# Clearing only the slot-table rows that the scatter can leave unwritten, with a runtime index list, in place of clearing the whole table

A Trainium2 kernel in raw Bass, reviewed for correctness before it was run.

## The reference

~~~python
import numpy as np
import jax
import jax.numpy as jnp
def _softmax(x, axis=-1):
    return jax.nn.softmax(x, axis=axis)
def _gelu(x):
    return jax.nn.gelu(x, approximate=True)
def _silu(x):
    return jax.nn.silu(x)
def _sigmoid(x):
    return jax.nn.sigmoid(x)
def _layernorm(x, axis=-1, eps=1e-05):
    m = jnp.mean(x, axis=axis, keepdims=True)
    v = jnp.var(x, axis=axis, keepdims=True)
    return (x - m) / jnp.sqrt(v + eps)
def _scatter_add(tgt, idx, src, axis=0):
    return tgt.at[idx].add(src)
def _segment_sum(src, seg, n):
    return jax.ops.segment_sum(src, seg, n)
kernel_name = 'mk_gnn_resnorm_d2_gnn_r32_40d893'
def setup_inputs(seed: int=0):
    np.random.seed(seed)
    _w = jnp.asarray
    def _rec_inputs():
        import jax
        import jax.numpy as jnp
        _gk = jax.random.key(seed)
        x = -0.0003713 + 1 * jax.random.normal(jax.random.fold_in(_gk, 1), (3125, 128), jnp.float32)
        src = jax.random.randint(jax.random.fold_in(_gk, 2), (100000,), 0, 3125, jnp.int32)
        dst = jnp.minimum((3125 * jax.random.uniform(jax.random.fold_in(_gk, 3), (100000,)) ** 2.0).astype(jnp.int32), 99999)
        _o = jnp.argsort(dst, stable=True)
        src = src[_o]
        dst = dst[_o]
        edge_attr_64 = -5.16925e-05 + 1.00005 * jax.random.normal(jax.random.fold_in(_gk, 11), (100000, 64), jnp.float32)
        edge_type_8 = jax.random.randint(jax.random.fold_in(_gk, 13), (100000,), 0, 8, jnp.int32)
        return (x, src, dst, edge_attr_64, edge_type_8)
    x, src, dst, edge_attr_64, edge_type_8 = _rec_inputs()
    def _L0_gnn_setup():
        import jax, jax.numpy as jnp
        import numpy as np
        N_NODES = 3125
        N_EDGES = 50000
        IN_CH = 128
        OUT_CH = 128
        EDGE_DIM = 64
        key = jax.random.key(seed)
        ks = jax.random.split(key, 7)
        x = jax.random.normal(ks[0], (N_NODES, IN_CH), dtype=jnp.float32)
        edge_index = jax.random.randint(ks[1], (2, N_EDGES), 0, N_NODES, dtype=jnp.int64)
        edge_attr = jax.random.normal(ks[2], (N_EDGES, EDGE_DIM), dtype=jnp.float32)
        lim1 = 1.0 / np.sqrt(IN_CH)
        W_lin = jax.random.uniform(ks[3], (IN_CH, OUT_CH), minval=-lim1, maxval=lim1, dtype=jnp.float32)
        b_lin = jax.random.uniform(ks[4], (OUT_CH,), minval=-lim1, maxval=lim1, dtype=jnp.float32)
        lim2 = 1.0 / np.sqrt(EDGE_DIM)
        W_edge = jax.random.uniform(ks[5], (EDGE_DIM, OUT_CH), minval=-lim2, maxval=lim2, dtype=jnp.float32)
        b_edge = jax.random.uniform(ks[6], (OUT_CH,), minval=-lim2, maxval=lim2, dtype=jnp.float32)
        return {'x': x, 'edge_index': edge_index, 'edge_attr': edge_attr, 'W_lin': W_lin, 'b_lin': b_lin, 'W_edge': W_edge, 'b_edge': b_edge}
    _L0_gnn_all = _L0_gnn_setup()
    _L0_gnn_in = {k: v for k, v in _L0_gnn_all.items() if k in ('W_lin', 'b_lin', 'W_edge', 'b_edge')}
    del _L0_gnn_all
    def _L1_gnn_setup():
        import jax, jax.numpy as jnp
        import numpy as np
        N = 3125
        E = 18750
        R = 8
        F = 128
        H = 128
        def rgcn_conv(x, src, dst, etype, W, root, bias):
            n, r = (x.shape[0], W.shape[0])
            msg = x[src]
            seg = dst * r + etype
            sums = jax.ops.segment_sum(msg, seg, num_segments=n * r)
            cnt = jax.ops.segment_sum(jnp.ones((src.shape[0],), dtype=x.dtype), seg, num_segments=n * r)
            h = (sums / jnp.maximum(cnt, 1.0)[:, None]).reshape(n, r, -1)
            return jnp.einsum('nrf,rfo->no', h, W) + x @ root + bias
        key = jax.random.key(seed)
        ks = jax.random.split(key, 12)
        s = 0.05
        x = jax.random.normal(ks[0], (N, F), dtype=jnp.float32)
        edge_index = jax.random.randint(ks[1], (2, E), 0, N, dtype=jnp.int64)
        edge_type = jnp.sort(jax.random.randint(ks[2], (E,), 0, R, dtype=jnp.int64))
        return {'x': x, 'edge_index': edge_index, 'edge_type': edge_type, 'W1': jax.random.normal(ks[3], (R, F, H), dtype=jnp.float32) * s, 'root1': jax.random.normal(ks[4], (F, H), dtype=jnp.float32) * s, 'b1': jax.random.normal(ks[5], (H,), dtype=jnp.float32) * s, 'W2': jax.random.normal(ks[6], (R, H, H), dtype=jnp.float32) * s, 'root2': jax.random.normal(ks[7], (H, H), dtype=jnp.float32) * s, 'b2': jax.random.normal(ks[8], (H,), dtype=jnp.float32) * s, 'W3': jax.random.normal(ks[9], (R, H, H), dtype=jnp.float32) * s, 'root3': jax.random.normal(ks[10], (H, H), dtype=jnp.float32) * s, 'b3': jax.random.normal(ks[11], (H,), dtype=jnp.float32) * s}
    _L1_gnn_all = _L1_gnn_setup()
    _L1_gnn_in = {k: v for k, v in _L1_gnn_all.items() if k in ('W1', 'root1', 'b1', 'W2', 'root2', 'b2', 'W3', 'root3', 'b3')}
    del _L1_gnn_all
    return {'x': x, 'src': src, 'dst': dst, 'edge_attr_64': edge_attr_64, 'edge_type_8': edge_type_8, 'L0_gnn_W_lin': _L0_gnn_in['W_lin'], 'L0_gnn_b_lin': _L0_gnn_in['b_lin'], 'L0_gnn_W_edge': _L0_gnn_in['W_edge'], 'L0_gnn_b_edge': _L0_gnn_in['b_edge'], 'L1_gnn_W1': _L1_gnn_in['W1'], 'L1_gnn_root1': _L1_gnn_in['root1'], 'L1_gnn_b1': _L1_gnn_in['b1'], 'L1_gnn_W2': _L1_gnn_in['W2'], 'L1_gnn_root2': _L1_gnn_in['root2'], 'L1_gnn_b2': _L1_gnn_in['b2'], 'L1_gnn_W3': _L1_gnn_in['W3'], 'L1_gnn_root3': _L1_gnn_in['root3'], 'L1_gnn_b3': _L1_gnn_in['b3']}
def reference(x, src, dst, edge_attr_64, edge_type_8, L0_gnn_W_lin, L0_gnn_b_lin, L0_gnn_W_edge, L0_gnn_b_edge, L1_gnn_W1, L1_gnn_root1, L1_gnn_b1, L1_gnn_W2, L1_gnn_root2, L1_gnn_b2, L1_gnn_W3, L1_gnn_root3, L1_gnn_b3):
    import jax
    import jax.numpy as jnp
    def _L0_gnn_ref(x, edge_index, edge_attr, W_lin, b_lin, W_edge, b_edge):
        import jax, jax.numpy as jnp
        import numpy as np
        N_NODES = 3125
        N_EDGES = 50000
        IN_CH = 128
        OUT_CH = 128
        EDGE_DIM = 64
        h = x @ W_lin + b_lin
        row, col = (edge_index[0], edge_index[1])
        x_j = h[col]
        msg = x_j + (edge_attr @ W_edge + b_edge)
        aggr = jax.ops.segment_sum(msg, row, num_segments=h.shape[0])
        return jax.nn.relu(aggr)
    def _L1_gnn_ref(x, edge_index, edge_type, W1, root1, b1, W2, root2, b2, W3, root3, b3):
        import jax, jax.numpy as jnp
        import numpy as np
        N = 3125
        E = 18750
        R = 8
        F = 128
        H = 128
        def rgcn_conv(x, src, dst, etype, W, root, bias):
            n, r = (x.shape[0], W.shape[0])
            msg = x[src]
            seg = dst * r + etype
            sums = jax.ops.segment_sum(msg, seg, num_segments=n * r)
            cnt = jax.ops.segment_sum(jnp.ones((src.shape[0],), dtype=x.dtype), seg, num_segments=n * r)
            h = (sums / jnp.maximum(cnt, 1.0)[:, None]).reshape(n, r, -1)
            return jnp.einsum('nrf,rfo->no', h, W) + x @ root + bias
        src, dst = (edge_index[0], edge_index[1])
        u = jax.nn.relu(rgcn_conv(x, src, dst, edge_type, W1, root1, b1))
        u = jax.nn.relu(rgcn_conv(u, src, dst, edge_type, W2, root2, b2))
        return rgcn_conv(u, src, dst, edge_type, W3, root3, b3)
    edge_index = jnp.stack([src, dst])
    x = _layernorm(x + _L0_gnn_ref(x, edge_index, edge_attr_64, L0_gnn_W_lin, L0_gnn_b_lin, L0_gnn_W_edge, L0_gnn_b_edge), axis=-1)
    x = _layernorm(x + _L1_gnn_ref(x, edge_index, edge_type_8, L1_gnn_W1, L1_gnn_root1, L1_gnn_b1, L1_gnn_W2, L1_gnn_root2, L1_gnn_b2, L1_gnn_W3, L1_gnn_root3, L1_gnn_b3), axis=-1)
    return x
_drawn_inputs = setup_inputs
def setup_inputs(seed=0):
    import zlib
    import numpy as np
    out = dict(_drawn_inputs(seed))
    spreads = {}
    factors = {}
    for name, (base, spread) in spreads.items():
        noise = np.random.default_rng([zlib.crc32(name.encode()), seed]).standard_normal(out[name].shape)
        drawn = base * np.exp(spread * noise) if base else spread * noise
        out[name] = jnp.asarray(drawn.astype(out[name].dtype))
    for name, factor in factors.items():
        out[name] = (out[name] * factor).astype(out[name].dtype)
    return out
~~~

## The kernel before

This version passed the check below.

Parts that the change does not touch are left out, as marked.

~~~python
from contextlib import ExitStack
import concourse.bass as bass
from concourse import mybir
F32 = mybir.dt.float32
F16 = mybir.dt.float16
I32 = mybir.dt.int32
ALU = mybir.AluOpType
ACT = mybir.ActivationFunctionType
AX = mybir.AxisListType
ET = mybir.EngineType
P = 128
D = 128
EA = 64
R = 8
EPS = 1e-5
CH = 8
CLAMPED = "a count of window starts at or before the tile, less one, cannot leave 0..NW-1"
def ds(start, size):
    return bass.ds(start, size)
def gnn_resnorm(nc, x, src, dst, edge_attr, edge_type, W_lin, b_lin, W_edge, b_edge, W1, root1, b1,
                W2, root2, b2, W3, root3, b3, out):
    N = x.shape[0]
    E = src.shape[0]
    NW = -(-N // P)
    LAST = N - (NW - 1) * P
    COLS = -(-E // (P * CH * 2)) * CH * 2
    FULL = E - (P - 1) * COLS
    EC = COLS // CH
    TC = -(-(E // P + NW) // CH)
    TILES = TC * CH
    HT = TILES // 2
    HC = COLS // 2
    SLOTS = TILES * P
    EA1 = EA + 1
    SUM = D + EA1
    META = 3
    PAY = EA + META
    FREE = 4095
    FREE_WIN = FREE >> 7
    CB = 11
    NB = 4
    LEAD = 14
    PACE = COLS * NB // (EC - LEAD) // NB * NB
    assert TC % NB == 1 and EC % 2 == 0 and (EC - LEAD) % NB == 0 and COLS % NB == 0 and NW % 2 == 1
    assert LEAD >= NB and FULL % CH == 0 and 0 < FULL
    assert FREE_WIN >= NW and COLS < 1 << CB and SLOTS >> CB < 64 and (N * R * P) >> CB < 1 << CB and (E + P - 1) < 1 << 24
    ctx = ExitStack()
    with ctx:
        def sb(name, shape, dt=F32):
            return ctx.enter_context(nc.sbuf_tensor(name, shape, dt))
        def sem(name):
            return ctx.enter_context(nc.semaphore(name))
        slot_rows = nc.dram_tensor("slot_rows", [SLOTS + COLS, PAY], F32).ap()
        y_table = [nc.dram_tensor(f"y_table{l}", [NW * P * R, D], F32).ap() for l in range(3)]
        slot_chunks = slot_rows[0:SLOTS, :].rearrange("(i k p) f -> i p k f", p=P, k=CH)
        y_rows = [y.rearrange("(n r) f -> n (r f)", r=R) for y in y_table]
        iota = sb("iota", [P, TILES])
        iota1 = sb("iota1", [P, P])
        iota_h = sb("iota_h", [P, TILES], F16)
        ones = sb("ones", [P, P])
        before = sb("before", [P, P])
        ident = sb("ident", [P, P])
        ident_h = sb("ident_h", [P, P], F16)
        half_h = sb("half_h", [P, P], F16)
        zeros = sb("zeros", [P, CH * PAY])
        eps = sb("eps", [P, 1])
        raw = sb("raw", [P, 3, COLS], I32)
        key = sb("key", [P, COLS], I32)
        key2 = sb("key2", [P, COLS], I32)
        win_h = sb("win_h", [P, COLS], F16)
        in_win = sb("in_win", [P, NW * COLS], F16)
        count_to = sb("count_to", [P, NW * COLS], F16)
        behind = sb("behind", [P, COLS])
        counts = sb("counts", [P, NW])
        tiles_i = sb("tiles_i", [P, NW], I32)
        base_i = sb("base_i", [P, NW], I32)
        tiles_f = sb("tiles_f", [P, NW])
        cum = sb("cum", [P, NW])
        start_tile = sb("start_tile", [P, 2, NW])
        base = sb("base", [P, NW])
        base_lo = sb("base_lo", [P, NW])
        base_hi = sb("base_hi", [P, NW])
        diag = sb("diag", [P, 2, 2, P], F16)
        start_col = sb("start_col", [NW, 1])
        started = sb("started", [NW, TILES])
        tile_win = sb("tile_win", [1, 2, TILES], I32)
        row_of = sb("row_of", [P, COLS], I32)
        meta = sb("meta", [P, COLS * META])
        pos_lo = sb("pos_lo", [P, COLS])
        pos_hi = sb("pos_hi", [P, COLS])
        code_lo = sb("code_lo", [P, COLS])
        code_hi = sb("code_hi", [P, COLS])
        dst_lo = sb("dst_lo", [P, COLS])
        dst_type = sb("dst_type", [P, COLS])
        ea_in = sb("ea_in", [P, 2, CH * EA])
        stage = sb("stage", [P, NB, CH * PAY])
        row_st = sb("row_st", [P, NB, CH], I32)
        slot_code = sb("slot_code", [P, TILES])
        slot_i = sb("slot_i", [P, TILES], I32)
        slot_k = sb("slot_k", [P, TILES], I32)
        slot_row = sb("slot_row", [P, TILES], I32)
        slot_used = sb("slot_used", [P, TILES])
        slot_lo = sb("slot_lo", [P, TILES])
        slot_type = sb("slot_type", [P, TILES])
        slot_w = sb("slot_w", [P, TILES])
        inv_cnt = sb("inv_cnt", [P, NW * R])
        sel_t = sb("sel_t", [P, CH * R])
        sel_tw = sb("sel_tw", [P, CH * R])
        w_sum = sb("w_sum", [P, CH])
        last_slots = sb("last_slots", [P, CH * (D + PAY)])
        idx_st = sb("idx_st", [P, NB, CH], I32)
        stats = sb("stats", [P, NW * 6])
        mv = sb("mv", [P, NW * 2])
# ... lines 114 to 119 left out
        CS = CH * (D + PAY)
# ... lines 121 to 123 left out
        h = late_a[:, 6144:6144 + NW * D]
        sort_h = late_a[:, 4096:4096 + NB * (4 * P + TILES + NW * R) // 2].bitcast(F16)
        cuts = [0]
        for width in (P, 2 * P, TILES, P, NW * R):
            cuts.append(cuts[-1] + NB * width)
        sel_lo, sel_lo_hi, sel_hi, sel_dst, sel_wt = (
            sort_h[:, a:z].rearrange("p (b m) -> p b m", b=NB) for a, z in zip(cuts, cuts[1:]))
        assert 4096 + (NB - 1) * CS <= 9344 and 4096 + cuts[-1] // 2 <= 9344
        sums = late_b[:, 0:NW * SUM]
        rooted = late_b[:, 0:NW * D]
        y_st = late_b[:, NW * D:NW * D + 2 * R * D].rearrange("p (b f) -> p b f", b=2)
        hT = late_b[:, NW * D + 2 * R * D:NW * D + 2 * R * D + 4 * P].rearrange("p (b f) -> p b f", b=2)
        nodes = late_b[:, 5760:5760 + NW * D]
        assert NW * D + 2 * R * D + 4 * P == 5760 and 5760 + NW * D <= NW * COLS // 2
        win_st = late_a[:, 9344:9344 + 2 * SUM].rearrange("p (b f) -> p b f", b=2)
        assert 6144 + NW * D == 9344 and 9344 + 2 * SUM <= NW * COLS // 2
        assert 2 * CH * P == 2048
        w_lin = sb("w_lin", [P, D])
        w_ea = sb("w_ea", [EA1, D])
        b_two = sb("b_two", [EA1, 2, D])
        WR = (R + 1) * D
        w_rel = [meta[:, 0:WR], meta[:, WR:2 * WR],
                 raw[:, :, :].rearrange("p a c -> p (a c)").bitcast(F32)[:, 0:WR]]
        bias = [sb(f"bias{l}", [P, D]) for l in range(3)]
        ps = ctx.enter_context(nc.psum_tensor("ps", [P, 8, 512], F32))
        ps_flat = ps[:, :, :].rearrange("p a b -> p (a b)")
        ACC = -(-NW * D // 512)
        TRN = [ps[:, 4 + half, 0:256].bitcast(F16) for half in range(2)]
        LOOK = ps[:, 6, 0:CH * R]
        assert ACC == 7 and 2 * SUM <= 512 and CH == 8
        names = ("tails_set iota_made zeros_made pool_const src_in dst_in type_in x_in w_in table_cleared "
                 "dve_step mask_made scan_made behind_made half_made rows_made counts_ready offsets_ready term_made term_added "
                 "start_turned started_made windows_made meta_made staged lo_picked codes_made "
                 "hi_picked sort_used slots_made slots_used idx_made sel_made picks_made turned "
                 "turned_copied pair_made tile_added looked looked_used w_step weighted "
                 "bias_made nodes_cleared chunk_begun n_staged h_staged n_turned n_copied n_made n_taken n_stat bn_step sd_made h_made h_turned "
                 "h_copied y_made y_taken_act y_taken_dve l_idx_made l_sel_made l_chunk_used "
                 "summed out_made out_in")
        S = {n: sem(n) for n in names.split()}
        ea_in_sem = [sem(f"ea_loaded{i}") for i in range(2)]
        scattered = [sem(f"scattered{i}") for i in range(NB)]
        slots_in = [sem(f"slots_in{i}") for i in range(NB)]
        gathered = [sem(f"gathered{i}") for i in range(NB)]
        l_gathered = [sem(f"l_gathered{i}") for i in range(2)]
        y_written = [sem(f"y_written{i}") for i in range(2)]
        NCONST = 8
        block = ctx.enter_context(nc.Block())
        def wait_used(eng, semaphore, value):
            if not (isinstance(value, int) and value == 0):
                eng.wait_ge(semaphore, value)
        def in_turns(eng, n, body, turns=2):
# ... lines 175 to 192 left out
        def _(sp):
            def edges(k, v, done):
                for p0, p1, n in ((0, 112, COLS), (112, 127, COLS), (127, 128, FULL)):
                    sp.dma_start(raw[p0:p1, k, 0:n],
                                 v[p0 * COLS:(p1 - 1) * COLS + n].rearrange("(p c) -> p c", c=n)
                                 ).then_inc(done, 16)
            sp.wait_ge(S["tails_set"], 1)
            edges(0, src, S["src_in"])
            edges(1, dst, S["dst_in"])
            edges(2, edge_type, S["type_in"])
            attr_by_col = bass.AP(tensor=edge_attr.tensor, offset=edge_attr.offset,
                                  ap=[[COLS * EA, P], [1, COLS * EA]])
            def load_attr(i, par, parts):
                sp.wait_ge(S["staged"], 3 * i + 3)
                for p0, p1 in parts:
                    sp.dma_start(ea_in[p0:p1, par, :], attr_by_col[p0:p1, ds(i * CH * EA, CH * EA)]
                                 ).then_inc(ea_in_sem[par], 32 // len(parts))
            for i in range(2):
                load_attr(i, i, ((0, P),))
            sp.wait_ge(S["zeros_made"], 1)
            sp.dma_start(slot_rows[0:SLOTS, :].rearrange("(p i) f -> p (i f)", p=P).rearrange(
                "p (i f) -> p i f", f=CH * PAY),
                zeros[:, :].unsqueeze(1).to_broadcast([P, TC, CH * PAY])).then_inc(S["table_cleared"], 16)
            with sp.Fori(1, FULL // CH // 2) as j:
                for par in range(2):
                    load_attr(2 * j + par, par, ((0, P),))
            with sp.Fori(FULL // CH // 2, EC // 2) as j:
                for par in range(2):
                    load_attr(2 * j + par, par, ((0, 112), (112, P - 1)))
            def load_x():
                sp.wait_ge(S["nodes_cleared"], 1)
                sp.dma_start(nodes[:, 0:(NW - 1) * D].rearrange("p (w f) -> p w f", f=D),
                             x[0:(NW - 1) * P, :].rearrange("(w p) f -> p w f", p=P)).then_inc(S["x_in"], 16)
                sp.dma_start(nodes[0:LAST, (NW - 1) * D:NW * D], x[(NW - 1) * P:N, :]).then_inc(S["x_in"], 16)
            def load_weights():
                sp.dma_start(w_lin[:, :], W_lin).then_inc(S["w_in"], 16)
                sp.dma_start(w_ea[0:EA, :], W_edge).then_inc(S["w_in"], 16)
                for i, b in enumerate((b_lin, b_edge)):
                    sp.dma_start(b_two[EA:EA1, i, :], b.rearrange("(a f) -> a f", a=1)).then_inc(S["w_in"], 16)
                for l, (W, root, b) in enumerate(((W1, root1, b1), (W2, root2, b2), (W3, root3, b3))):
                    sp.dma_start(w_rel[l][:, 0:R * D].rearrange("f (r o) -> f r o", r=R),
                                 W.rearrange("r f o -> f r o")).then_inc(S["w_in"], 16)
                    sp.dma_start(w_rel[l][:, R * D:(R + 1) * D], root).then_inc(S["w_in"], 16)
                    sp.dma_start(bias[l][:, :], b.rearrange("(a f) -> a f", a=1).to_broadcast([P, D])
                                 ).then_inc(S["w_in"], 16)
            load_x()
            for b in range(NB):
                sp.wait_ge(scattered[b], 16 * CH * -(-(EC - b) // NB))
            sp.wait_ge(S["sort_used"], COLS + NB)
            def load_slots(i, b, n):
                sp.wait_ge(S["slots_used"], i + 1)
                sp.dma_start(slots[b][:, :, D:D + PAY],
                             slot_chunks[ds(i, 1), :, :, :].squeeze(0)
                             ).then_inc(slots_in[b], 16)
                if isinstance(i, int) and i == NB - 1:
                    load_weights()
            in_turns(sp, TC, load_slots, NB)
            for l in range(3):
                def store_y(w, par, n):
# ... lines 252 to 259 left out
            sp.wait_ge(S["out_in"], 32)
        @block.gpsimd
        def _(pool):
            nc.gpsimd.memset(raw[:, :, FULL:COLS], FREE).then_inc(S["tails_set"], 1)
            nc.gpsimd.iota(iota[:, :], pattern=[[1, TILES]], base=0, channel_multiplier=0,
                           allow_small_or_imprecise_dtypes=True).then_inc(S["iota_made"], 1)
            nc.gpsimd.memset(zeros[:, :], 0.0).then_inc(S["zeros_made"], 1)
            nc.gpsimd.memset(ones[:, :], 1.0).then_inc(S["pool_const"], 1)
            nc.gpsimd.memset(meta[:, :], 1.0).then_inc(S["pool_const"], 1)
            nc.gpsimd.iota(iota_h[:, :], pattern=[[1, TILES]], base=0, channel_multiplier=0,
                           allow_small_or_imprecise_dtypes=True).then_inc(S["pool_const"], 1)
            nc.gpsimd.iota(iota1[:, :], pattern=[[1, P]], base=1, channel_multiplier=0,
                           allow_small_or_imprecise_dtypes=True).then_inc(S["pool_const"], 1)
            pool.wait_ge(S["pool_const"], 4)
            nc.gpsimd.affine_select(out=ident[:, :], in_=ones[:, :], compare_op=ALU.is_equal, fill=0.0, base=0,
                                    pattern=[[1, P]], channel_multiplier=-1).then_inc(S["pool_const"], 1)
            nc.gpsimd.affine_select(out=ident_h[:, :], in_=ones[:, :], compare_op=ALU.is_equal, fill=0.0,
                                    base=0, pattern=[[1, P]], channel_multiplier=-1
                                    ).then_inc(S["pool_const"], 1)
            nc.gpsimd.affine_select(out=before[:, :], in_=ones[:, :], compare_op=ALU.is_gt, fill=0.0, base=0,
                                    pattern=[[1, P]], channel_multiplier=-1).then_inc(S["pool_const"], 1)
            nc.gpsimd.memset(eps[:, :], EPS).then_inc(S["pool_const"], 1)
            pool.wait_ge(S["table_cleared"], 16)
            def scatter(i, b, n):
                pool.wait_ge(S["staged"], 3 * i + 9)
                pool.sem_inc(S["chunk_begun"], 1)
                for k in range(CH):
                    nc.gpsimd.indirect_dma_start(
                        out=slot_rows, out_offset=bass.IndirectOffsetOnAxis(ap=row_st[:, b, k:k + 1], axis=0),
                        in_=stage[:, b, PAY * k:PAY * (k + 1)], in_offset=None).then_inc(scattered[b], 16)
            in_turns(pool, EC, scatter, NB)
            def gather_x(i, b, n):
                pool.wait_ge(S["idx_made"], i + 1)
                pool.sem_inc(S["chunk_begun"], 1)
                for k in range(CH):
                    nc.gpsimd.indirect_dma_start(
                        out=slots[b][:, k, 0:D], out_offset=None, in_=x,
                        in_offset=bass.IndirectOffsetOnAxis(ap=idx_st[:, b, k:k + 1], axis=0)
                        ).then_inc(gathered[b], 16)
            in_turns(pool, TC, gather_x, NB)
            pool.wait_ge(S["tile_added"], TILES + CH)
            def stage_sums(w, par, n):
                pool.wait_ge(S["n_turned"], w + 1)
                nc.gpsimd.tensor_copy(win_st[:, par, :], sums[:, ds(w * SUM, SUM)]
                                      ).then_inc(S["n_staged"], 1)
            in_turns(pool, NW, stage_sums)
            for l in range(3):
                if l:
                    pool.wait_ge(S["h_made"], NW + ACC * l)
                def stage_h(w, par, n):
                    if l == 0:
                        pool.wait_ge(S["h_made"], w + 1)
                    pool.wait_ge(S["h_turned"], w + (l * NW + 1))
                    nc.gpsimd.tensor_copy(win_st[:, par, 0:D], (h if l else nodes)[:, ds(w * D, D)]
                                          ).then_inc(S["h_staged"], 1)
                in_turns(pool, NW, stage_h)
                pool.wait_ge(y_written[0], 16 * (NW // 2 + 1) * (l + 1))
                pool.wait_ge(y_written[1], 16 * (NW // 2) * (l + 1))
                def gather_y(i, par, n):
                    pool.wait_ge(S["l_idx_made"], i + (l * TC + 1))
                    pool.wait_ge(S["l_chunk_used"], i + (l * TC + 1))
                    pool.sem_inc(S["chunk_begun"], 1)
                    for k in range(CH):
                        nc.gpsimd.indirect_dma_start(
                            out=rows[:, par, k, :], out_offset=None, in_=y_table[l],
                            in_offset=bass.IndirectOffsetOnAxis(ap=idx_st[:, par, k:k + 1], axis=0)).then_inc(l_gathered[par], 16)
                in_turns(pool, TC, gather_y)
        @block.scalar
        def _(act):
# ... lines 329 to 332 left out
            def build_rows(i, par, loaded, b, n):
                act.wait_ge(ea_in_sem[par], 32 * loaded + 32)
                wait_used(act, scattered[b], 16 * CH * n)
                st = stage[:, b, :].rearrange("p (k f) -> p k f", f=PAY)
                copy(st[:, :, 0:EA], ea_in[:, par, :].rearrange("p (k f) -> p k f", f=EA)
                     ).then_inc(S["staged"], 1)
                if isinstance(i, int) and i == 0:
                    act.wait_ge(S["meta_made"], 1)
                copy(st[:, :, EA:PAY], meta[:, ds(i * CH * META, CH * META)].rearrange("p (k f) -> p k f", f=META)
                     ).then_inc(S["staged"], 1)
                if isinstance(i, int) and i == 0:
                    act.wait_ge(S["rows_made"], 1)
                copy(row_st[:, b, :], row_of[:, ds(i * CH, CH)]).then_inc(S["staged"], 1)
            def weigh_codes(c, b):
# ... lines 347 to 349 left out
                ins.then_inc(S["codes_made"], 1)
            act.wait_ge(S["pool_const"], NCONST)
            copy(half_h[:, :], ident[:, :], scale=0.5).then_inc(S["half_made"], 1)
            for i in range(LEAD):
                build_rows(i, i % 2, i // 2, i % NB, i // NB)
# ... lines 355 to 383 left out
            for l in range(3):
# ... lines 385 to 394 left out
                def edge_idx(i, par, n):
                    wait_used(act, l_gathered[par], 16 * CH * n + 16 * CH * l * (TC // 2 + 1 - par))
                    copy(idx_st[:, par, :], slot_row[:, ds(i * CH, CH)]).then_inc(S["l_idx_made"], 1)
                in_turns(act, TC, edge_idx)
            root_of_var(1)
        @block.tensor
        def _(pe):
# ... lines 402 to 406 left out
            def clear(banks):
                for b in banks:
                    nc.tensor.matmul(ps[:, b, :], zeros[:, 0:P], zeros[:, 0:512],
                                     start=True, stop=False, skip_group_check=True)
            def add(o, a, b):
                return nc.tensor.matmul(o, a, b, start=False, stop=False, skip_group_check=True)
            def whole(o, a, b):
                return nc.tensor.matmul(o, a, b, start=True, stop=True, skip_group_check=True)
            def windows(k, i):
# ... lines 416 to 418 left out
                return w
            pe.wait_ge(S["pool_const"], NCONST)
            pe.wait_ge(S["zeros_made"], 1)
            pe.wait_ge(S["half_made"], 1)
            zeros_h = zeros[:, 0:P // 2].bitcast(F16)
# ... lines 424 to 451 left out
            def sort_column(c, b, n):
                pe.wait_ge(S["codes_made"], c + 1)
                pe.wait_ge(S["hi_picked"], c + 1)
                for q in range(2):
                    for s in range(2):
                        add(ps[:, 2 * q + s, 0:HT], sel_lo_hi[:, b, q * P:(q + 1) * P],
                            sel_hi[:, b, s * HT:(s + 1) * HT])
                add(ps[:, 4, 0:NW * R], sel_dst[:, b, :], sel_wt[:, b, :]).then_inc(S["sort_used"], 1)
            in_turns(pe, COLS, sort_column, NB)
            pe.wait_ge(S["slots_made"], 1)
            def general(i, b, n):
# ... lines 463 to 487 left out
                pe.sem_inc(S["slots_used"], 1)
            in_turns(pe, TC, general, NB)
            pe.wait_ge(S["bias_made"], 1)
            pe.wait_ge(S["w_in"], 16 * 13)
            def turn_sums(w, par, n):
                pe.wait_ge(S["n_staged"], w + 1)
                nc.tensor.transpose(ps[:, par, 0:P], win_st[:, par, 0:D], ident[:, :])
                nc.tensor.transpose(ps[0:EA1, par, P:2 * P], win_st[:, par, D:SUM], ident[:, :]
                                    ).then_inc(S["n_turned"], 1)
            def node_sums(w, par, n):
# ... lines 498 to 503 left out
            for l in range(3):
                def turn_h(w, par, n):
                    pe.wait_ge(S["h_staged"], w + (l * NW + 1))
                    nc.tensor.transpose(ps[:, par, 0:P], win_st[:, par, 0:D], ident[:, :]
                                        ).then_inc(S["h_turned"], 1)
                def make_y(w, par, n):
# ... lines 510 to 521 left out
                def relational(i, par, n):
                    w = windows(1, i)
                    pe.wait_ge(S["l_sel_made"], i + (l * TC + 1))
                    pe.wait_ge(l_gathered[par], 16 * CH * n + 16 * CH * (l * (TC // 2 + 1 - par) + 1))
                    for k in range(CH):
                        m = add(ps_flat[:, ds(w[k] * D, D)], sel_f[:, par, k, :], rows[:, par, k, :])
                    m.then_inc(S["l_chunk_used"], 1)
                in_turns(pe, TC, relational)
        @block.vector
        def _(dve):
            dve.sem_inc(S["tile_added"], CH)
            dve.sem_inc(S["n_taken"], 2)
            dve.sem_inc(S["y_taken_dve"], 2)
            v = nc.vector
            steps = [0]
            def then(ins):
                ins.then_inc(S["dve_step"], 1)
                steps[0] += 1
                dve.wait_ge(S["dve_step"], steps[0])
            def bits(o, i, a, op, b=None, op2=None):
                then(v.tensor_scalar(o, i, a, b, op, op2) if op2 is not None else
                     v.tensor_scalar(o, i, a, None, op))
            def rank(k, index, slot, between=None):
                bits(key[:, :], index, 7, ALU.arith_shift_right)
                then(v.tensor_copy(win_h[:, :], key[:, :]))
                def mask(w):
                    v.tensor_scalar(in_win[:, ds(w * COLS, COLS)], win_h[:, :], iota[:, ds(w, 1)], None,
                                    ALU.is_equal).then_inc(S["mask_made"], 1)
                def scan(w):
                    at = ds(w * COLS, COLS)
                    dve.wait_ge(S["mask_made"], w + (k * NW + 1))
                    v.tensor_tensor_scan(count_to[:, at], in_win[:, at], in_win[:, at], 0.0, ALU.add, ALU.max
                                         ).then_inc(S["scan_made"], 1)
                mask(0)
                with dve.Fori(0, NW - 1) as w:
                    mask(w + 1)
                    scan(w)
                scan(NW - 1)
                dve.wait_ge(S["scan_made"], NW * (k + 1))
                v.tensor_copy(counts[:, :], count_to[:, :].rearrange("p (w c) -> p w c", c=COLS)[:, :, COLS - 1]
                              ).then_inc(S["counts_ready"], 1)
                if between is not None:
                    between()
                dve.wait_ge(S["offsets_ready"], k + 1)
                then(v.tensor_scalar(tiles_i[:, :], ps[:, 5, 256:256 + NW], float(P - 1), None, ALU.add))
                bits(tiles_i[:, :], tiles_i[:, :], 7, ALU.arith_shift_right)
                then(v.tensor_copy(tiles_f[:, :], tiles_i[:, :]))
                then(v.tensor_tensor_scan(cum[:, :], tiles_f[:, :], tiles_f[:, :], 0.0, ALU.add, ALU.max))
                then(v.tensor_tensor(start_tile[:, k, :], cum[:, :], tiles_f[:, :], ALU.subtract))
                then(v.scalar_tensor_tensor(base[:, :], start_tile[:, k, :], float(P), ps[:, 5, 0:NW],
                                            ALU.mult, ALU.add))
                then(v.tensor_copy(tiles_i[:, :], base[:, :]))
                bits(base_i[:, :], tiles_i[:, :], CB, ALU.arith_shift_right)
                then(v.tensor_scalar(base_hi[:, :], base_i[:, :], float(1 << CB - 1), None, ALU.mult))
                bits(base_i[:, :], tiles_i[:, :], (1 << CB) - 1, ALU.bitwise_and)
                then(v.tensor_scalar(base_lo[:, :], base_i[:, :], 0.5, None, ALU.mult))
                def term(w, par, n):
                    at = ds(w * COLS, COLS)
                    dve.wait_ge(S["term_added"], w + (k * NW + 1))
                    for part, of in enumerate((base_lo, base_hi)):
                        v.tensor_scalar(diag[:, par, part, :], ident_h[:, :], of[:, ds(w, 1)], None, ALU.mult)
                    v.tensor_tensor(count_to[:, at], count_to[:, at], in_win[:, at], ALU.mult
                                    ).then_inc(S["term_made"], 1)
                in_turns(dve, NW, term)
                dve.wait_ge(S["term_added"], NW * (k + 1) + 2)
                then(v.tensor_scalar(slot[:, :].rearrange("p (q c) -> p q c", q=2), ps[:, 6:8, 0:HC],
                                     2.0, -1.0, ALU.mult, ALU.add))
            def tile_windows(k):
                dve.wait_ge(S["start_turned"], k + 1)
                then(v.tensor_copy(start_col[:, :], ps[0:NW, 5, 0:1]))
                v.tensor_scalar(started[:, :], iota[0:NW, :], start_col[:, 0:1], None, ALU.is_ge
                                ).then_inc(S["started_made"], 1)
                dve.wait_ge(S["windows_made"], k + 1)
                then(v.tensor_scalar(tile_win[0:1, k, :].rearrange("p (q t) -> p q t", q=2),
                                     ps[0:1, 6:8, 0:HT], -1.0, None, ALU.add))
            def rest_of_rows():
                then(v.tensor_scalar(behind[:, :], raw[:, 0, :], float(FREE), 0.5, ALU.is_equal, ALU.mult))
                v.scalar_tensor_tensor(behind[:, :], iota[:, 0:COLS], float(SLOTS + 1), behind[:, :],
                                       ALU.add, ALU.mult).then_inc(S["behind_made"], 1)
                dve.wait_ge(S["pool_const"], NCONST)
                meta_v = meta[:, :].rearrange("p (c f) -> p c f", f=META)
                bits(key[:, :], raw[:, 0, :], P - 1, ALU.bitwise_and)
                then(v.tensor_scalar(meta_v[:, :, 1], key[:, :], 1.0, None, ALU.add))
                dve.wait_ge(S["dst_in"], 48)
                v.tensor_copy(meta_v[:, :, 2], raw[:, 1, :]).then_inc(S["meta_made"], 1)
            dve.wait_ge(S["iota_made"], 1)
            dve.wait_ge(S["src_in"], 48)
            rank(0, raw[:, 0, :], row_of, rest_of_rows)
            dve.sem_inc(S["rows_made"], 1)
            tile_windows(0)
            rank(1, raw[:, 1, :], key)
            bits(key2[:, :], key[:, :], P - 1, ALU.bitwise_and)
            then(v.tensor_copy(pos_lo[:, :], key2[:, :]))
            bits(key2[:, :], key[:, :], 7, ALU.arith_shift_right)
            then(v.tensor_copy(pos_hi[:, :], key2[:, :]))
            bits(key[:, :], raw[:, 1, :], P - 1, ALU.bitwise_and)
            then(v.tensor_copy(dst_lo[:, :], key[:, :]))
            dve.wait_ge(S["type_in"], 48)
            then(v.scalar_tensor_tensor(dst_type[:, :], win_h[:, :], float(R), raw[:, 2, :], ALU.mult, ALU.add))
            then(v.scalar_tensor_tensor(code_hi[:, :], raw[:, 0, :], float(R), raw[:, 2, :], ALU.mult, ALU.add))
            then(v.scalar_tensor_tensor(code_lo[:, :], code_hi[:, :], float(P), dst_lo[:, :], ALU.mult, ALU.add))
            then(v.tensor_scalar(key[:, :], code_lo[:, :], 1.0, None, ALU.add))
            bits(key2[:, :], key[:, :], CB, ALU.arith_shift_right)
            then(v.tensor_copy(code_hi[:, :], key2[:, :]))
# ... lines 626 to 630 left out
            def pick(o, n, scalar):
                return v.tensor_scalar(o, iota_h[:, 0:n], scalar, None, ALU.is_equal)
            def sort_picks(c, b, n):
                dve.wait_ge(S["sort_used"], c + 1)
                pick(sel_lo[:, b, :], P, pos_lo[:, ds(c, 1)]).then_inc(S["lo_picked"], 1)
                pick(sel_hi[:, b, :], TILES, pos_hi[:, ds(c, 1)])
                pick(sel_dst[:, b, :], P, dst_lo[:, ds(c, 1)])
                pick(sel_wt[:, b, :], NW * R, dst_type[:, ds(c, 1)]).then_inc(S["hi_picked"], 1)
# ... lines 639 to 641 left out
            then(v.tensor_copy(halves, ps[:, 2:4, 0:HT]))
            then(v.scalar_tensor_tensor(halves, ps[:, 0:2, 0:HT], float(1 << CB), halves, ALU.mult, ALU.add))
            then(v.tensor_scalar(slot_used[:, :], slot_code[:, :], 0.0, None, ALU.is_gt))
            then(v.tensor_scalar(slot_i[:, :], slot_code[:, :], -1.0, 0.0, ALU.add, ALU.max))
            bits(slot_k[:, :], slot_i[:, :], P - 1, ALU.bitwise_and)
            then(v.tensor_copy(slot_lo[:, :], slot_k[:, :]))
            bits(slot_row[:, :], slot_i[:, :], 7, ALU.arith_shift_right)
            bits(slot_k[:, :], slot_row[:, :], R - 1, ALU.bitwise_and)
            then(v.tensor_copy(slot_type[:, :], slot_k[:, :]))
            then(v.tensor_scalar(inv_cnt[:, :], ps[:, 4, 0:NW * R], 1.0, None, ALU.max))
            then(v.reciprocal(inv_cnt[:, :], inv_cnt[:, :]))
            dve.sem_inc(S["slots_made"], 1)
            def one_hots(i, b, n):
                par = b % 2
                dve.wait_ge(S["slots_used"], i + (NB - 1))
                for half in range(2):
                    at = slot_lo[:, ds(i * CH + 4 * half, 4)].unsqueeze(2).to_broadcast([P, 4, P])
                    m = v.tensor_tensor(sel_s[:, par, 4 * half:4 * half + 4, :],
                                        iota[:, 0:P].unsqueeze(1).to_broadcast([P, 4, P]), at, ALU.is_equal)
# ... lines 661 to 668 left out
            def take_chunk(i, b, n):
# ... lines 670 to 680 left out
                v.tensor_tensor(t, iota[:, 0:R].unsqueeze(1).to_broadcast([P, CH, R]),
                                slot_type[:, ds(i * CH, CH)].unsqueeze(2).to_broadcast([P, CH, R]),
                                ALU.is_equal).then_inc(S["w_step"], 1)
                dve.wait_ge(S["w_step"], 2 * i + 1)
                dve.wait_ge(S["looked"], 2 * i + 4)
                v.tensor_tensor(sel_tw[:, :], LOOK, sel_t[:, :], ALU.mult).then_inc(S["looked_used"], 1)
                dve.wait_ge(S["looked_used"], i + 1)
                wait_used(dve, S["weighted"], i)
# ... lines 689 to 693 left out
            in_turns_ahead(dve, TC, one_hots, take_chunk, NB)
            dve.wait_ge(S["w_in"], 16 * 13)
            v.tensor_tensor(w_ea[EA:EA1, :], b_two[EA:EA1, 0, :], b_two[EA:EA1, 1, :], ALU.add
                            ).then_inc(S["bias_made"], 1)
            dve.wait_ge(S["x_in"], 32)
            def add_node_sums(w, par, n):
                dve.wait_ge(S["n_made"], w + 3)
# ... lines 701 to 720 left out
            for l in range(3):
# ... lines 722 to 728 left out
                def weighted_one_hots(i, par, n):
                    dve.wait_ge(S["l_chunk_used"], i + (l * TC + 1))
                    for k in range(CH):
                        m = v.tensor_scalar(sel_f[:, par, k, :], iota[:, 0:P], slot_lo[:, ds(i * CH + k, 1)],
                                            slot_w[:, ds(i * CH + k, 1)], ALU.is_equal, ALU.mult)
                    m.then_inc(S["l_sel_made"], 1)
                in_turns(dve, TC, weighted_one_hots)
                dve.wait_ge(S["l_chunk_used"], TC * (l + 1) + 2)
                for b in range(ACC):
                    n = min(512, NW * D - 512 * b)
                    at = ds(512 * b, n)
                    v.tensor_tensor(h[:, at], ps[:, b, 0:n], rooted[:, at], ALU.add).then_inc(S["h_made"], 1)
            dve.wait_ge(S["h_made"], NW + 3 * ACC)
            then(v.tensor_tensor(h[:, :], h[:, :], nodes[:, :], ALU.add))
            for w in range(NW):
                v.bn_stats(stats[:, 6 * w:6 * w + 6], h[:, w * D:(w + 1) * D]).then_inc(S["n_stat"], 1)
            norm(h, 1, None).then_inc(S["out_made"], 1)
_INS = ["x", "src", "dst", "edge_attr_64", "edge_type_8", "L0_gnn_W_lin", "L0_gnn_b_lin", "L0_gnn_W_edge",
        "L0_gnn_b_edge", "L1_gnn_W1", "L1_gnn_root1", "L1_gnn_b1", "L1_gnn_W2", "L1_gnn_root2", "L1_gnn_b2",
        "L1_gnn_W3", "L1_gnn_root3", "L1_gnn_b3"]
def kernel(**inputs):
# ... lines 750 to 755 left out
    for name in _INS:
        a = _np.ascontiguousarray(inputs[name])
        arrays[f"in_{name}_dram"] = a
        args.append(nc.dram_tensor(f"in_{name}_dram", a.shape, _mybir.dt.from_np(a.dtype), kind="ExternalInput").ap())
    shape = inputs["x"].shape
    args.append(nc.dram_tensor("out_dram", shape, _mybir.dt.float32, kind="ExternalOutput").ap())
# ... lines 762 to 765 left out
~~~

## The change

The slot table in DRAM was zeroed in full before edges were scattered into it, although almost every row is overwritten. This version zeroes only the tiles past the guaranteed minimum tile count, with one static DMA, and the last tile of each source window, with eight indirect DMAs. The Vector engine derives the block indices from the cumulative tile counts during the first ranking pass. Windows without edges are sent to a dummy region between the table and the overflow rows.

~~~diff
--- before.py
+++ after.py
@@ -33,25 +33,29 @@
     SLOTS = TILES * P
     EA1 = EA + 1
     SUM = D + EA1
     META = 3
+    ZB = 8
+    SPARE = TILES - (E + P - 1) // P
     PAY = EA + META
     FREE = 4095
     FREE_WIN = FREE >> 7
     CB = 11
     NB = 4
     LEAD = 14
     PACE = COLS * NB // (EC - LEAD) // NB * NB
     assert TC % NB == 1 and EC % 2 == 0 and (EC - LEAD) % NB == 0 and COLS % NB == 0 and NW % 2 == 1
+    assert 0 < SPARE and SPARE % 2 == 0 and SPARE // 2 <= P // ZB
     assert LEAD >= NB and FULL % CH == 0 and 0 < FULL
     assert FREE_WIN >= NW and COLS < 1 << CB and SLOTS >> CB < 64 and (N * R * P) >> CB < 1 << CB and (E + P - 1) < 1 << 24
     ctx = ExitStack()
     with ctx:
         def sb(name, shape, dt=F32):
             return ctx.enter_context(nc.sbuf_tensor(name, shape, dt))
         def sem(name):
             return ctx.enter_context(nc.semaphore(name))
-        slot_rows = nc.dram_tensor("slot_rows", [SLOTS + COLS, PAY], F32).ap()
+        slot_rows = nc.dram_tensor("slot_rows", [SLOTS + NW * P + COLS, PAY], F32).ap()
+        slot_blocks = slot_rows.rearrange("(b r) f -> b (r f)", r=P // ZB)
         y_table = [nc.dram_tensor(f"y_table{l}", [NW * P * R, D], F32).ap() for l in range(3)]
         slot_chunks = slot_rows[0:SLOTS, :].rearrange("(i k p) f -> i p k f", p=P, k=CH)
         y_rows = [y.rearrange("(n r) f -> n (r f)", r=R) for y in y_table]
         iota = sb("iota", [P, TILES])
@@ -61,9 +65,9 @@
         before = sb("before", [P, P])
         ident = sb("ident", [P, P])
         ident_h = sb("ident_h", [P, P], F16)
         half_h = sb("half_h", [P, P], F16)
-        zeros = sb("zeros", [P, CH * PAY])
+        zeros = sb("zeros", [P, P // ZB * PAY])
         eps = sb("eps", [P, 1])
         raw = sb("raw", [P, 3, COLS], I32)
         key = sb("key", [P, COLS], I32)
         key2 = sb("key2", [P, COLS], I32)
@@ -77,8 +81,12 @@
         tiles_f = sb("tiles_f", [P, NW])
         cum = sb("cum", [P, NW])
         start_tile = sb("start_tile", [P, 2, NW])
         base = sb("base", [P, NW])
+        empty = sb("empty", [P, NW])
+        last_tile = sb("last_tile", [P, NW])
+        to_clear = sb("to_clear", [P, 1])
+        clear_idx = sb("clear_idx", [P, ZB], I32)
         base_lo = sb("base_lo", [P, NW])
         base_hi = sb("base_hi", [P, NW])
         diag = sb("diag", [P, 2, 2, P], F16)
         start_col = sb("start_col", [NW, 1])
@@ -150,9 +158,9 @@
         ACC = -(-NW * D // 512)
         TRN = [ps[:, 4 + half, 0:256].bitcast(F16) for half in range(2)]
         LOOK = ps[:, 6, 0:CH * R]
         assert ACC == 7 and 2 * SUM <= 512 and CH == 8
-        names = ("tails_set iota_made zeros_made pool_const src_in dst_in type_in x_in w_in table_cleared "
+        names = ("tails_set iota_made zeros_made pool_const src_in dst_in type_in x_in w_in spare_cleared to_clear_made last_cleared "
                  "dve_step mask_made scan_made behind_made half_made rows_made counts_ready offsets_ready term_made term_added "
                  "start_turned started_made windows_made meta_made staged lo_picked codes_made "
                  "hi_picked sort_used slots_made slots_used idx_made sel_made picks_made turned "
                  "turned_copied pair_made tile_added looked looked_used w_step weighted "
@@ -209,11 +217,12 @@
                                  ).then_inc(ea_in_sem[par], 32 // len(parts))
             for i in range(2):
                 load_attr(i, i, ((0, P),))
             sp.wait_ge(S["zeros_made"], 1)
-            sp.dma_start(slot_rows[0:SLOTS, :].rearrange("(p i) f -> p (i f)", p=P).rearrange(
-                "p (i f) -> p i f", f=CH * PAY),
-                zeros[:, :].unsqueeze(1).to_broadcast([P, TC, CH * PAY])).then_inc(S["table_cleared"], 16)
+            sp.dma_start(slot_rows[SLOTS - SPARE * P:SLOTS, :].rearrange("(p i) f -> p (i f)", p=P).rearrange(
+                "p (i f) -> p i f", f=SPARE * PAY // 2),
+                zeros[:, 0:SPARE * PAY // 2].unsqueeze(1).to_broadcast([P, 2, SPARE * PAY // 2])
+                ).then_inc(S["spare_cleared"], 16)
             with sp.Fori(1, FULL // CH // 2) as j:
                 for par in range(2):
                     load_attr(2 * j + par, par, ((0, P),))
             with sp.Fori(FULL // CH // 2, EC // 2) as j:
@@ -278,9 +287,16 @@
                                     ).then_inc(S["pool_const"], 1)
             nc.gpsimd.affine_select(out=before[:, :], in_=ones[:, :], compare_op=ALU.is_gt, fill=0.0, base=0,
                                     pattern=[[1, P]], channel_multiplier=-1).then_inc(S["pool_const"], 1)
             nc.gpsimd.memset(eps[:, :], EPS).then_inc(S["pool_const"], 1)
-            pool.wait_ge(S["table_cleared"], 16)
+            pool.wait_ge(S["zeros_made"], 1)
+            pool.wait_ge(S["spare_cleared"], 16)
+            pool.wait_ge(S["to_clear_made"], 1)
+            for k in range(ZB):
+                nc.gpsimd.indirect_dma_start(
+                    out=slot_blocks, out_offset=bass.IndirectOffsetOnAxis(ap=clear_idx[0:NW, k:k + 1], axis=0),
+                    in_=zeros[0:NW, :], in_offset=None).then_inc(S["last_cleared"], 16)
+            pool.wait_ge(S["last_cleared"], 16 * ZB)
             def scatter(i, b, n):
                 pool.wait_ge(S["staged"], 3 * i + 9)
                 pool.sem_inc(S["chunk_begun"], 1)
                 for k in range(CH):
@@ -540,8 +556,19 @@
                 dve.wait_ge(S["dve_step"], steps[0])
             def bits(o, i, a, op, b=None, op2=None):
                 then(v.tensor_scalar(o, i, a, b, op, op2) if op2 is not None else
                      v.tensor_scalar(o, i, a, None, op))
+            def clear_last_tiles():
+                then(v.tensor_scalar(empty[:, :], tiles_f[:, :], 0.0, None, ALU.is_equal))
+                then(v.scalar_tensor_tensor(last_tile[:, :], iota[:, 0:NW], float(TILES + 1), cum[:, :],
+                                            ALU.add, ALU.subtract))
+                then(v.tensor_tensor(empty[:, :], empty[:, :], last_tile[:, :], ALU.mult))
+                then(v.scalar_tensor_tensor(last_tile[:, :], cum[:, :], -1.0, empty[:, :], ALU.add, ALU.add))
+                then(v.scalar_tensor_tensor(last_tile[:, :], last_tile[:, :], float(ZB), ident[:, 0:NW],
+                                            ALU.mult, ALU.mult))
+                then(v.tensor_reduce(to_clear[:, :], last_tile[:, :], AX.X, ALU.add))
+                v.tensor_scalar(clear_idx[:, :], iota[:, 0:ZB], to_clear[:, 0:1], None, ALU.add
+                                ).then_inc(S["to_clear_made"], 1)
             def rank(k, index, slot, between=None):
                 bits(key[:, :], index, 7, ALU.arith_shift_right)
                 then(v.tensor_copy(win_h[:, :], key[:, :]))
                 def mask(w):
@@ -569,8 +596,10 @@
                 then(v.tensor_tensor_scan(cum[:, :], tiles_f[:, :], tiles_f[:, :], 0.0, ALU.add, ALU.max))
                 then(v.tensor_tensor(start_tile[:, k, :], cum[:, :], tiles_f[:, :], ALU.subtract))
                 then(v.scalar_tensor_tensor(base[:, :], start_tile[:, k, :], float(P), ps[:, 5, 0:NW],
                                             ALU.mult, ALU.add))
+                if k == 0:
+                    clear_last_tiles()
                 then(v.tensor_copy(tiles_i[:, :], base[:, :]))
                 bits(base_i[:, :], tiles_i[:, :], CB, ALU.arith_shift_right)
                 then(v.tensor_scalar(base_hi[:, :], base_i[:, :], float(1 << CB - 1), None, ALU.mult))
                 bits(base_i[:, :], tiles_i[:, :], (1 << CB) - 1, ALU.bitwise_and)
@@ -595,9 +624,9 @@
                 then(v.tensor_scalar(tile_win[0:1, k, :].rearrange("p (q t) -> p q t", q=2),
                                      ps[0:1, 6:8, 0:HT], -1.0, None, ALU.add))
             def rest_of_rows():
                 then(v.tensor_scalar(behind[:, :], raw[:, 0, :], float(FREE), 0.5, ALU.is_equal, ALU.mult))
-                v.scalar_tensor_tensor(behind[:, :], iota[:, 0:COLS], float(SLOTS + 1), behind[:, :],
+                v.scalar_tensor_tensor(behind[:, :], iota[:, 0:COLS], float(SLOTS + NW * P + 1), behind[:, :],
                                        ALU.add, ALU.mult).then_inc(S["behind_made"], 1)
                 dve.wait_ge(S["pool_const"], NCONST)
                 meta_v = meta[:, :].rearrange("p (c f) -> p c f", f=META)
                 bits(key[:, :], raw[:, 0, :], P - 1, ALU.bitwise_and)
~~~

## The check

The check is the build for the chip, then a run in the instruction-level simulator with its race detector on. The run must end, and the outputs must be finite and agree with the reference within bounds. The ways it can end:

A. it passes
B. a data race: two accesses to the same memory (SBUF, PSUM or DRAM) that nothing orders, a PSUM bank conflict among them
C. a semaphore race: a wait that different increments can meet, or an increment or clear that is not ordered with a wait and can change what the wait sees
D. deadlock or hang: instructions wait on each other for ever, whether the build finds the cycle, the simulator stops, or the run times out
E. NaN or inf turns up in an output or on the way
F. wrong values: finite, but they differ from the reference by more than the check allows
G. a read of memory that was never written or still holds another tile's data, or an access out of bounds
H. the build refuses the kernel: no space, an operand or instruction that the hardware rules do not allow, or a check of the builder such as low-precision accumulation
I. the chip stops the program with an error

## The review, before the run

Sizes: N=3125 gives NW=25. E=100000 gives COLS=784, FULL=432, EC=98, TC=101, TILES=808 and SLOTS=103424. PAY is 67 and SPARE = 808 − 100127//128 = 808 − 782 = 26. SPARE is even and 13 ≤ 16, so the new assert holds.

**Coverage.** Window w owns tiles `[start_tile, cum)`, and every tile but the last is filled with 128 distinct rows. The last tile, `cum-1`, is cleared by the indirect DMAs. The total number of tiles is at least ceil(100000/128) = 782. Tiles at or past the final `cum` therefore lie in the statically cleared 782..807. No row that `load_slots` reads is left unwritten.

**Index arithmetic.** For a non-empty window, `empty` becomes 0 and `last_tile` is `cum-1`. For an empty one, `(w + TILES + 1 - cum) + cum - 1` gives `TILES + w`. Multiplying by ZB and `ident[:, 0:NW]`, then reducing over X, leaves 8·tile on partition w. `clear_idx` adds 0..7. The largest index is (808+24)·8+7 = 6663. `slot_blocks` has (103424+3200+784)/16 = 6713 rows exactly, so the index is in bounds and the rearrange divides evenly. All values are exact in fp32, and the int32 write matches existing practice. Tiles are distinct between windows and blocks are distinct between the eight DMAs.

**Overflow rows.** `behind` now starts at `SLOTS + NW * P + 1`, so free edges land on 106624..107407, past the dummy region and inside the table. In the second ranking, free positions give `pos_hi` = −1, still outside the 808 columns of `sel_hi`. Doubled values stay near 17 bits, as before.

**Static DMA shape.** 26·128 rows split over 128 partitions give 1742 elements each, viewed as 2×871. The source `zeros[:, 0:SPARE * PAY // 2]` is 871 wide, and `zeros` is now 1072 wide.

**Ordering of clears and scatters.**
- A window's last tile may lie in the spare region. Pool waits `spare_cleared` 16 before it issues the indirect clears.
- All eight clears increment `last_cleared`. Pool waits `16 * ZB` = 128 before the first scatter.
- SP reads the table only after the full `scattered[b]` counts. Those scatters follow both clears.

**SBUF inputs of the clears.**
- `zeros` is covered by `zeros_made`, and no shown line rewrites it.
- `clear_idx` is covered by `to_clear_made`, incremented once under `if k == 0`, and never rewritten.

**DVE chain.** Every dependent step goes through `then`. Only the final write to `clear_idx` uses another semaphore, and DVE does not read it. `steps` advances in straight-line Python. `ident` is safe because `rest_of_rows`, called as `between()` earlier in rank 0, waits `pool_const` NCONST. `cum` is overwritten only in rank 1, after its reads have completed. No new PSUM access is added.

**Deadlock.** Pool now waits for rank 0 before it scatters. Rank 0 needs SP's index loads, Pool's constants, PE's offsets and ACT's `half_made`. None of these waits on a scatter. ACT's `build_rows` waits on `rows_made` and later on `scattered`, which lie downstream of `to_clear_made`. There is no cycle.

**Resources.** Two more semaphores bring the visible count to about 86. `zeros` grows by 2144 bytes per partition and the four new tensors add about 240. The listed SBUF tensors total roughly 204.6 KB, against about 213 KB usable by the Trainium skill's "SBUF — State Buffer" page. The omitted allocation lines appear mostly to be overlays of `in_win` and `count_to`.

**Least trust.** The SBUF margin and the builder's acceptance of the new instructions deserve the least trust. The latter covers the positional `tensor_reduce(..., AX.X, ALU.add)` and the 25-row indirect DMA with 4288-byte rows. `AX` already exists and has no use in the other shown code, so an omitted line probably uses it the same way. The scatter already uses the same indirect form, so nothing visible argues against either.

Chances: A 84%, B 4%, C 1%, D 2%, E 1%, F 2%, G 2%, H 4%, I 0%.

Forecast: A.

## The result

The version passed the check.

## An earlier try

An earlier version of this change failed with a data race:

~~~text
RaceCondition: Single-core race (core 0)
WRITE(slot_rows) without proper synchronization with prior op WRITE(slot_rows) that updates spare_cleared to 16, but this WRITE only waited on spare_cleared >= 0. Both are SDMA packets (numbered per (queue, engine) ring, over the whole run, in the order their producers registered them): prior is packets on HWDGE queue of SP (qSPDynamicHW) engines 0,1,2,3,4,5,6,7,8,9,10,11,12,13,14,15 (#11 on engine 0); current is packet #0 on SWDGE queue 0 (qPoolDynamic) engine 4: different DMA queues, and nothing but a waited semaphore orders packets across queues. Remedy: wait the earlier DMA's semaphore bef [cut]
Prior Instruction I-67 :  SP DMACopy wait:S[zeros_made]>=1 out=[dt.float32@slot_rows_set+6706432:[[871, 256], [1, 1], [1, 871]]] in=[dt.float32@zeros_set:[[1072, 128], [0, 2], [1, 871]]] queue=qSPDynamicHW mode=Copy oob_is_err=True cce_op=AluOpType.bypass single_packet=False ant_dge_precooked=False  update:S[spare_cleared]+=16
[cut]
~~~

From that version to this one:

~~~diff
--- before.py
+++ after.py
@@ -283,25 +283,25 @@
             nc.gpsimd.affine_select(out=ident[:, :], in_=ones[:, :], compare_op=ALU.is_equal, fill=0.0, base=0,
                                     pattern=[[1, P]], channel_multiplier=-1).then_inc(S["pool_const"], 1)
             nc.gpsimd.affine_select(out=ident_h[:, :], in_=ones[:, :], compare_op=ALU.is_equal, fill=0.0,
                                     base=0, pattern=[[1, P]], channel_multiplier=-1
                                     ).then_inc(S["pool_const"], 1)
             nc.gpsimd.affine_select(out=before[:, :], in_=ones[:, :], compare_op=ALU.is_gt, fill=0.0, base=0,
                                     pattern=[[1, P]], channel_multiplier=-1).then_inc(S["pool_const"], 1)
             nc.gpsimd.memset(eps[:, :], EPS).then_inc(S["pool_const"], 1)
             pool.wait_ge(S["zeros_made"], 1)
+            pool.wait_ge(S["spare_cleared"], 16)
             pool.wait_ge(S["to_clear_made"], 1)
             for k in range(ZB):
                 nc.gpsimd.indirect_dma_start(
                     out=slot_blocks, out_offset=bass.IndirectOffsetOnAxis(ap=clear_idx[0:NW, k:k + 1], axis=0),
                     in_=zeros[0:NW, :], in_offset=None).then_inc(S["last_cleared"], 16)
             pool.wait_ge(S["last_cleared"], 16 * ZB)
-            pool.wait_ge(S["spare_cleared"], 16)
             def scatter(i, b, n):
                 pool.wait_ge(S["staged"], 3 * i + 9)
                 pool.sem_inc(S["chunk_begun"], 1)
                 for k in range(CH):
                     nc.gpsimd.indirect_dma_start(
                         out=slot_rows, out_offset=bass.IndirectOffsetOnAxis(ap=row_st[:, b, k:k + 1], axis=0),
                         in_=stage[:, b, PAY * k:PAY * (k + 1)], in_offset=None).then_inc(scattered[b], 16)
             in_turns(pool, EC, scatter, NB)
             def gather_x(i, b, n):
~~~

## Which parts matter

Each of these was run through the same check:

- the change without its part at lines 154 to 215 (from `names = ("tails_set iota_made zeros_made pool_const src_in dst_in type`) of the kernel before: was refused by the build ("AssertionError: Failed to broadcast [[1072, 128], [1, 1], [1, 1072]] to [128, 101, 536] /   line 790, in kernel: gnn_resnorm(nc, *args) /   line 200, in gnn_resnorm: @block.sync")

## Why

The change rests on three orderings and on one count of rows. The earlier try decides the first ordering.

**Static clear before indirect clears.** The static DMA zeroes tiles 782..807 and increments `spare_cleared`. The eight indirect DMAs zero each window's last tile. The two sets can overlap. The last tile of the final window is the total tile count less one, the total is at least 782, and 783 or more puts that tile in the spare region.

In this version Pool executes `pool.wait_ge(S["spare_cleared"], 16)` before the loop over `ZB`, so the static write has landed before any indirect clear is issued.

The earlier try had the same wait after the loop, just before `scatter`. It failed on two writes of `slot_rows`: the SP DMA that "updates spare_cleared to 16" and an SWDGE packet that "only waited on spare_cleared >= 0". That packet is an indirect clear by deduction, since the scatters already stood behind the wait and the packet is #0 on its ring. The instruction itself is cut from the message. Both writers store zeros, so the order could not have changed a value, yet the detector refused the pair. Moving this one wait is the whole difference between the two versions.

**Clears before scatters.** A scatter writes real edges into the same last tiles. Pool waits `pool.wait_ge(S["last_cleared"], 16 * ZB)`, which is 128. Eight DMAs add 16 each, so 128 is reached only when all eight are complete. A smaller count, or no wait, would let a late zero overwrite an edge (not run).

**Indices before clears.** `clear_idx` is written once, under `if k == 0`, and increments `to_clear_made`, for which Pool waits. Without the condition the second ranking would rewrite the indices with destination tiles, with nothing in the shown code holding it back from Pool's reads (not run). The use of `ident` is ordered because `between()` runs `rest_of_rows`, which waits `pool_const` for NCONST, earlier in the same ranking.

**Coverage and bounds.** Every tile of a window except its last is filled with 128 distinct rows. The last tile is cleared, and everything past the total lies in the spare region. Block numbers reach at most (808+24)·8+7 = 6663, against 107408/16 = 6713 blocks. Without the added `NW * P` rows there would be 6513 blocks, and an empty window from number 6 on would point outside (not run).

**The part left out.** With the old names and the old static DMA kept, the build stopped at "Failed to broadcast [[1072, 128], [1, 1], [1, 1072]] to [128, 101, 536]". `zeros` is now one block of 1072 wide, so a DMA that takes all of it no longer matches the old 536-wide view. The new slice `zeros[:, 0:SPARE * PAY // 2]`, 871 wide, matches its own view. This settles only that the old static DMA cannot stand beside the resized `zeros`. It says nothing of the semaphores.

**What stays open.** The empty-window branch is hardly exercised. Source nodes are drawn uniformly, so a full window expects about 4096 edges and the short last one about 1696. The arithmetic for `TILES + w` therefore rests on reading. It is also not shown whether the detector compares exact rows or something coarser.

## On a chip

By the code, the order of these DRAM writes on a chip rests on full completion counts (16 and 128), which the Trainium skill's page "DMA: Bandwidth & Descriptors" names as the ordering an author has. Nothing shown gives a chip run, the time saved, or the behaviour when a window is empty.

## The review in hindsight

The forecast was right, and the step that decided it is in the ordering section: "A window's last tile may lie in the spare region. Pool waits `spare_cleared` 16 before it issues the indirect clears." That is exactly the pair of writes on which the earlier try failed. The review checked where the wait stands, and not only that it exists somewhere before the scatter.

The coverage count (782 tiles at least, 782..807 cleared), the block bound (6663 against 6713) and the reason why `ident` is ready also hold on a second reading. The SBUF sum of about 204.6 KB agrees with the listed tensors.

The place named as least trusted was the SBUF margin and the builder's acceptance of the new instructions. The build took them. The earlier try shows that a delicate point was the position of one wait among the four that Pool makes around the clears, which the review closed in a bullet.

One small gap: the empty-window formula was worked out, but the review did not say that these inputs practically never reach it, so a pass would not test it.

## What to carry to other kernels

When one large initialisation is split into a static part and an index-driven part, check whether the two can touch the same rows, and place the wait between them, not only before the later consumer. Two writes of the same value still count as a race in this check. When several DMAs that can be in flight together share one semaphore, wait for the full sum of their increments. When a source buffer is resized, look at every use that takes the whole of it.
